# A change to a kernel

A Trainium2 kernel in raw Bass. Each change is traced through the code before it is run; then its result is given, and at the end why.

## The inputs

From the reference program:

~~~python
kernel_name = 'mk_xattn_seq_d4_seqx_r4_5b8101'
~~~

The reference program's inputs, by name, type and shape:

~~~text
x: float32 [32, 128, 256]
ctx_1024: float32 [32, 128, 256]
mask_SxS2_ik0: int32 [128, 128]
mask_Bx1x1xS2_if1: int32 [32, 1, 1, 128]
L0_xattn_Wq1: float32 [16, 256, 16]
L0_xattn_Wk1: float32 [16, 256, 16]
L0_xattn_Wv1: float32 [16, 256, 16]
L0_xattn_Wq2: float32 [16, 256, 16]
L0_xattn_Wk2: float32 [16, 256, 16]
L0_xattn_Wv2: float32 [16, 256, 16]
L0_xattn_ln1_g: float32 [256]
L0_xattn_ln1_b: float32 [256]
L0_xattn_ln2_g: float32 [256]
L0_xattn_ln2_b: float32 [256]
L0_xattn_ln3_g: float32 [256]
L0_xattn_ln3_b: float32 [256]
L0_xattn_fc1_w: float32 [256, 256]
L0_xattn_fc1_b: float32 [256]
L0_xattn_fc2_w: float32 [256, 256]
L0_xattn_fc2_b: float32 [256]
L1_xattn_self_wq: float32 [256, 256]
L1_xattn_self_bq: float32 [256]
L1_xattn_self_wk: float32 [256, 256]
L1_xattn_self_bk: float32 [256]
L1_xattn_self_wv: float32 [256, 256]
L1_xattn_self_bv: float32 [256]
L1_xattn_self_wo: float32 [256, 256]
L1_xattn_self_bo: float32 [256]
L1_xattn_cross_wq: float32 [256, 256]
L1_xattn_cross_bq: float32 [256]
L1_xattn_cross_wk: float32 [256, 256]
L1_xattn_cross_bk: float32 [256]
L1_xattn_cross_wv: float32 [256, 256]
L1_xattn_cross_bv: float32 [256]
L1_xattn_cross_wo: float32 [256, 256]
L1_xattn_cross_bo: float32 [256]
L1_xattn_ff_w1: float32 [256, 1024]
L1_xattn_ff_b1: float32 [1024]
L1_xattn_ff_w2: float32 [1024, 256]
L1_xattn_ff_b2: float32 [256]
L1_xattn_n1_g: float32 [256]
L1_xattn_n1_b: float32 [256]
L1_xattn_n2_g: float32 [256]
L1_xattn_n2_b: float32 [256]
L1_xattn_n3_g: float32 [256]
L1_xattn_n3_b: float32 [256]
L2_xattn_Wq: float32 [256, 1024]
L2_xattn_bq: float32 [1024]
L2_xattn_Wk: float32 [256, 1024]
L2_xattn_bk: float32 [1024]
L2_xattn_Wv: float32 [256, 1024]
L2_xattn_bv: float32 [1024]
L2_xattn_Wo: float32 [1024, 256]
L2_xattn_bo: float32 [256]
L2_xattn_gamma: float32 [256]
L2_xattn_beta: float32 [256]
L3_xattn_W_qkv: float32 [768, 256]
L3_xattn_b_qkv: float32 [768]
L3_xattn_W_o: float32 [256, 256]
L3_xattn_b_o: float32 [256]
L3_xattn_ln_gamma: float32 [256]
L3_xattn_ln_beta: float32 [256]
~~~

## The kernel

This version passes the check below. Parts that the changes do not touch are left out, as marked.

~~~python
from contextlib import ExitStack
import numpy as np
import concourse.bass as bass
from concourse import mybir
ALU = mybir.AluOpType
ACT = mybir.ActivationFunctionType
AX_X = mybir.AxisListType.X
F32 = mybir.dt.float32
F32R = mybir.dt.float32r
BF16 = mybir.dt.bfloat16
I32 = mybir.dt.int32
P = 128
BATCH, SEQ, D, HEADS = 32, 128, 256, 16
# ... lines 14 to 16 left out
STREAMS = 4
ROUNDS = BATCH // STREAMS
ATTS = 6
HU = HEADS // 2
# ... lines 21 to 23 left out
WIDE = 4
MASKED_BY_LENGTH = (0, 1)
# ... lines 26 to 30 left out
COLUMN_BIASES = [("f0", FF0), ("q2", D), ("k2", D), ("q3", D), ("k3", D), ("f1", FF1),
# ... lines 32 to 47 left out
CB_AT, CB_COLS = offsets(COLUMN_BIASES, lambda n: n // P)
ROW_AT, ROW_COLS = offsets(ROWS)
CONSTS = [("ident", P), ("causal", P), ("khead", 4), ("qhead", HU), ("iota", P)]
C_AT, C_COLS = offsets(CONSTS)
LN_OF = {("att", 0): "ln0", ("att", 1): "ln1", ("ff", 1): "lnf", ("att", 2): "ln2", ("att", 3): "ln3",
         ("ff", 3): "lnh", ("att", 4): "ln4", ("att", 5): "ln5"}
XT_AFTER = [None, ("att", 0), ("att", 1), ("ff", 1), ("att", 2), ("att", 3), ("ff", 3), ("att", 4)]
XT_FOR_ATT = [0, 1, 3, 4, 6, 7]
def make_order():
    extra = {}
# ... lines 58 to 65 stand in the diff
        2: [(3, 0, "E1"), (3, 1, "E2"), (3, 2, "E3"), (5, 0, "K"), (5, 1, "XT", 4), (6, 0, "Q"), (7, 0, "V")],
        3: [(3, 0, "E1"), (3, 1, "E2"), (3, 2, "E3"), (4, 1, "XT", 5), (4, 2, "F1", 0), (4, 2, "F1", 1), (5, 1, "F2"),
            (5, 2, "K", 0), (6, 0, "K", 1), (6, 1, "XT", 6), (6, 2, "Q", 0), (6, 2, "Q", 1), (7, 0, "V", 0),
            (7, 1, "V", 1)],
        4: [(3, 0, "E3"), (5, 0, "K"), (5, 1, "XT", 7), (6, 0, "Q"), (7, 0, "V")],
        5: [(3, 0, "E1"), (3, 1, "E2"), (3, 2, "E3")],
    }
    for s in range(STREAMS):
        for a, pieces in plan.items():
            for step, slot, kind, *c in pieces:
                b = a + (kind in ("K", "Q", "V", "L"))
                put(8 * a + 2 * s + step, slot, kind, *((s,) if kind in ("CT", "CM") else (c[0], s) if kind == "XT"
                    else (b, s, c[0] if c else 0)))
# ... lines 79 to 84 stand in the diff
        out += [("S", n + 1)] * live(n + 1)
        out += [("PV", n - 1, 0)] * live(n - 1)
        out += extra.pop((n, 1), [])
        out += [("PV", n - 1, 1)] * live(n - 1)
        out += extra.pop((n, 2), [])
# ... lines 90 to 95 stand in the diff
    return n // (2 * STREAMS), n // 2 % STREAMS, n % 2
# ... lines 97 to 106 stand in the diff
    return [(after[n[:2]], n[2]) for n in norms() if n[:2] in after], after
INDEX = {
    "tile": [it for it in ORDER if it[0] in BY_ACT | BY_DVE],
    "tile_act": [it for it in ORDER if it[0] in BY_ACT],
    "tile_dve": [it for it in ORDER if it[0] in BY_DVE],
    "unit": [it[1] for it in ORDER if it[0] == "S"],
    "half": [it[1:] for it in ORDER if it[0] == "PV"],
    "ctx": [it[1] for it in ORDER if it[0] == "PV" and it[2] == 1 and (it[1] % 2 == 1 or unit(it[1])[0] == WIDE)],
    "e1": [it[1:] for it in ORDER if it[0] == "E1"],
    "residual": [it[1:3] for it in ORDER if it[0] == "E1" and it[1] in (0, 1)],
    "norm": norms(),
    "xb": xb_pieces()[0],
    "length": [it[1:] for it in ORDER if it[0] == "L"],
    "k_narrow": [it[1:3] for it in ORDER if it[0] == "K" and it[1] != WIDE],
    "q_narrow": [it[1:3] for it in ORDER if it[0] == "Q" and it[1] != WIDE],
    "q0": [it[1:3] for it in ORDER if it[0] == "Q" and it[1] in MASKED_BY_LENGTH],
    "stream": list(range(STREAMS)),
    "wide": [n for n in range(UNITS) if unit(n)[0] == WIDE],
}
COUNT = {k: len(v) for k, v in INDEX.items()}
AT = {k: {key: i for i, key in enumerate(v)} for k, v in INDEX.items()}
XB_AFTER = xb_pieces()[1]
def build(nc, x, ctx_in, mask_ss, mask_bs, weights, col_bias, row_vec, consts, out):
    with ExitStack() as stack:
        def sb(name, shape, dt=F32):
            return stack.enter_context(nc.sbuf_tensor(name, shape, dt))
        def sem(name):
            return stack.enter_context(nc.semaphore(name))
        W = sb("W", [P, W_COLS])
# ... lines 136 to 148 stand in the diff
        x_in, c_in = per_stream("x_in", [P, D]), per_stream("c_in", [P, D])
        X, XB = per_stream("X", [P, D]), per_stream("XB", [P, D])
        XT, CT = per_stream("XT", [P, D]), per_stream("CT", [P, D])
        seen0, seen1 = per_stream("seen0_", [P, 1]), per_stream("seen1_", [P, 1])
        mask_rows_i, mask_rows_b = per_pair("mask_bs_i", [64, P], I32), per_pair("mask_bs_b", [64, P], BF16)
        mask_row = [slice(32 * (s % 2), 32 * (s % 2) + 1) for s in range(STREAMS)]
        mask_bs_i = [mask_rows_i[s // 2][mask_row[s], :] for s in range(STREAMS)]
        mask_bs_b = [mask_rows_b[s // 2][mask_row[s], :] for s in range(STREAMS)]
        def wide_and_parts(name, cols, parts):
            offset = nc.sbuf_base
            return sb(name, [P, cols]), [nc.alloc_sbuf_tensor_at(part, [P, n], F32R, offset=offset + 4 * at)[:, :]
                                         for part, at, n in parts]
        QT, KT, Qall, Qhigh, Qlow, Kspread = [], [], [], [], [], []
        for i in range(2):
            q, parts = wide_and_parts(f"QT{i}", 8 * P, [(f"Qhigh{i}_0", 0, D), (f"Qhigh{i}_1", D, D), (f"Qlow{i}", 2 * D, D)])
            QT, Qall, Qhigh, Qlow = QT + [q], Qall + [q[:, 3 * D:4 * D]], Qhigh + [parts[0:2]], Qlow + [parts[2]]
            k, parts = wide_and_parts(f"KT{i}", 2 * 8 * P, [(f"Kspread{i}_{u}", u * 8 * P, 8 * P) for u in range(2)])
            KT, Kspread = KT + [k], Kspread + [parts]
        Kall, Kparts = sb("Kall", [P, D]), [sb(f"Kparts{u}", [P, D]) for u in range(2)]
        V16, V64 = per_pair("V16_", [P, HEADS, 32]), per_pair("V64_", [P, HEADS * DK2])
        OT, O, OnT = per_pair("OT", [P, 8 * P]), per_pair("O", [P, D]), per_pair("OnT", [P, D])
        KTp, CmT = [v[:, 0:D] for v in V64], [v[:, D:2 * D] for v in V64]
        LB = [v[0:HU, 2 * D:2 * D + HU * P // 2].bitcast(BF16) for v in V64]
        q0 = per_pair("q0_", [P, 2, HU])
        rsum = per_pair("rsum", [P, HEADS])
        Pr = per_pair("Pr", [P, HU * P])
        PT = per_pair("PT", [P, 4 * P])
# ... lines 176 to 182 stand in the diff
        SC = [ps("SC0", 1024), ps("SC1", 1024)]
        OTp = ps("OTp", 512)
        M = [ps(f"M{i}", 512) for i in range(3)]
        w_in = {name: sem(f"w_{name}") for name, _ in WEIGHTS}
        rows_in, rows_late_in, cols_in, consts_in, masks_in = (sem("rows_in"), sem("rows_late_in"), sem("cols_in"),
                                                               sem("consts_in"), sem("masks_in"))
        m_loaded, mask_done = [sem(f"m_loaded{s}") for s in range(STREAMS)], sem("mask_done")
        x_loaded, c_loaded, stored = ([sem(f"x_loaded{s}") for s in range(STREAMS)],
                                      [sem(f"c_loaded{s}") for s in range(STREAMS)],
                                      [sem(f"stored{s}") for s in range(STREAMS)])
        ready_dve, ready_act = sem("ready_dve"), sem("ready_act")
        cols_scaled = sem("cols_scaled")
        scores = sem("scores")
        context = sem("context")
        tile_full = sem("tile_full")
        tile_act = sem("tile_act")
        tile_dve = sem("tile_dve")
        probs = sem("probs")
# ... lines 201 to 214 stand in the diff
        wide_sum, wide_rec, wide_norm = sem("wide_sum"), sem("wide_rec"), sem("wide_norm")
        def weight(name, k, a, b):
            n = dict(WEIGHTS)[name]
# ... lines 218 to 224 stand in the diff
            def wait_nth(s, kind, i):
                assert s in from_one
                eng.wait_ge(s, r * COUNT[kind] + (max(i + 1, 0) + 1))
# ... lines 228 to 238 stand in the diff
        @block.sync
        def _(sp):
            def load(r, s):
                sp.dma_start(x_in[s][:, :], x[r * STREAMS + s, :, :]).then_inc(x_loaded[s], 16)
                sp.dma_start(c_in[s][:, :], ctx_in[r * STREAMS + s, :, :]).then_inc(c_loaded[s], 16)
# ... lines 244 to 248 left out
            for s in range(STREAMS):
                sp.sem_inc(stored[s], 16)
            sp.dma_start(Pr[0][:, 0:C_COLS], consts[:, :]).then_inc(consts_in, 16)
            load(0, 0)
            for name in ("k0", "q0", "v0"):
# ... lines 254 to 257 left out
            sp.dma_start(RV[:, 0:early], row_vec[0:1, 0:early].to_broadcast([P, early])).then_inc(rows_in, 16)
            sp.dma_start(CB[:, :], col_bias[:, :]).then_inc(cols_in, 16)
# ... lines 260 to 262 left out
            sp.dma_start(RV[:, early:ROW_COLS],
                         row_vec[0:1, early:ROW_COLS].to_broadcast([P, ROW_COLS - early])).then_inc(rows_late_in, 16)
            for name, _n in WEIGHTS[8:]:
                load_weight(name)
            def store(r, s):
                value = sp.to_reg(r * COUNT["norm"] + (AT["norm"][("att", 5, s)] + 1))
                sp.wait_ge(consts_in, 16)
                sp.wait_ge(normed, value)
                sp.dma_start(out[r * STREAMS + s, :, :], X[s][:, :]).then_inc(stored[s], 16)
            with sp.Fori(1, ROUNDS) as r:
                for s in range(STREAMS):
                    value = sp.to_reg((r - 1) * STREAMS + (s + 1))
                    sp.wait_ge(consts_in, 16)
                    sp.wait_ge(cm_done, value)
# ... lines 277 to 284 left out
        def _(pe):
            pe.wait_ge(ready_act, 1)
            pe.wait_ge(ready_dve, 1)
            with pe.Fori(0, ROUNDS) as r:
                wait, wait_nth = waiter(pe, r)
                def free_tile(it):
                    i = AT["tile"][it]
                    if i >= len(M):
                        old = INDEX["tile"][i - len(M)]
                        if old[0] in BY_ACT:
                            wait(tile_act, "tile_act", old)
                        else:
                            wait(tile_dve, "tile_dve", old)
                    else:
                        wait_nth(tile_act, "tile_act", -1)
                        wait_nth(tile_dve, "tile_dve", -1)
# ... lines 301 to 320 left out
                for it in ORDER:
# ... lines 322 to 324 left out
                    if kind == "XT":
# ... lines 326 to 329 left out
                        else:
                            wait(normed, "norm", (*XT_AFTER[j], s))
                            src = X[s]
                        turn(tile_of(it), src, KC).then_inc(tile_full, 1)
                    elif kind == "CT":
                        s = it[1]
                        pe.wait_ge(c_loaded[s], r * 16 + 16)
                        turn(tile_of(it), c_in[s], KC).then_inc(tile_full, 1)
                    elif kind == "CM":
                        s = it[1]
                        wait(cm_done, "stream", s)
                        turn(tile_of(it), O[s % 2], KC).then_inc(tile_full, 1)
                    elif kind in ("K", "V"):
                        _, a, s, c = it
                        if a in (0, 2):
                            wait(tile_act, "tile_act", ("XT", XT_FOR_ATT[a], s))
                            src = XT[s]
                        elif a == 1:
                            wait(tile_act, "tile_act", ("CM", s))
                            src = CmT[s % 2]
                        else:
                            wait(tile_act, "tile_act", ("CT", s))
# ... lines 352 to 356 left out
                    elif kind == "Q":
                        _, a, s, c = it
                        wait(tile_act, "tile_act", ("XT", XT_FOR_ATT[a], s))
                        by_weight(it, f"q{a}", XT[s], 4 if a == WIDE else 2, 4 * c)
                    elif kind == "L":
                        _, a, s, c = it
                        wait(q0_done, "q0", (a, s))
                        wait(tile_dve, "tile_dve", ("K", a, s, 0))
                        pe.matmul(tile_of(it)[0:HU, 0:P], q0[s % 2][:, c, :], KTp[s % 2][:, c * P:(c + 1) * P],
                                  start=True, stop=True).then_inc(tile_full, 1)
                    elif kind == "S":
                        n = it[1]
                        a, s, c = unit(n)
                        wait_nth(probs, "unit", n - 2)
                        q, k, sc = QT[s % 2], KT[s % 2], SC[c]
                        if a == WIDE:
                            wait(tile_act, "tile_act", ("Q", a, s, c))
                            wait(tile_dve, "tile_dve", ("K", a, s, c))
                            for j in range(HU):
                                rows, cols = 64 * (j % 2), (4 * c + j // 2) * P
                                at = (4 * (j % 2) + j // 2) * P
                                last = pe.matmul(sc[:, at:at + P], q[rows:rows + 64, cols:cols + P],
                                                 k[rows:rows + 64, cols:cols + P], start=True, stop=True,
                                                 skip_group_check=True)
                            last.then_inc(scores, 1)
# ... lines 382 to 389 stand in the diff
                            rows = slice(64 * u, 64 * u + 64)
                            parts = Kspread[s % 2][u]
                            terms = [(Qhigh[s % 2][u][:, c * P:(c + 1) * P], parts[:, c * 512:(c + 1) * 512]),
                                     (Qlow[s % 2][rows, c * P:(c + 1) * P], parts[rows, c * 512:(c + 1) * 512])]
                            heads = lambda mask: mask.unsqueeze(1).to_broadcast([mask.shape[0], 4, P])
                            if a == 0:
                                terms.append((ident_b[:, :], heads(causal_b[:, :])))
                            if a in MASKED_BY_LENGTH:
                                terms.append((ones_b[0:HU, :], LB[c][:, u * 512:(u + 1) * 512]))
                            if a == 2:
                                terms.append((ident_b[:, :], heads(mask_ss_b[:, :])))
                            if a == 3:
                                wait(mask_done, "stream", s)
                                terms.append((ones_b[mask_row[s], :], heads(mask_bs_b[s])))
                            last = product(sc[:, u * 512:(u + 1) * 512], *zip(*terms))
                        last.then_inc(scores, 1)
                    elif kind == "T":
                        _, n, u = it
                        if unit(n)[0] == WIDE:
                            wait(wide_norm, "wide", n)
                        else:
                            wait(probs, "unit", n)
                        turn(tile_of(it), Pr[n % 2][:, u * 512:(u + 1) * 512], 4).then_inc(tile_full, 1)
                    elif kind == "PV":
                        _, n, u = it
                        a, s, c = unit(n)
                        wait(tile_act, "tile_act", ("T", n, u))
                        if c == 0 and u == 0 or a == WIDE:
                            if n == 0:
                                wait_nth(context_out, "ctx", -1)
                            else:
                                before = [m for m in INDEX["ctx"] if m < n][-1]
                                wait(context_out, "ctx", before)
                        if n % 2 == 0 and u == 0 or a == WIDE:
                            wait(tile_dve, "tile_dve", ("V", a, s, c if a == WIDE else 0))
# ... lines 425 to 437 left out
                    elif kind == "E1":
                        _, a, s, _c = it
                        wait(context_out, "ctx", 8 * a + 2 * s + 1)
                        turn(tile_of(it), OT[s % 2], 4).then_inc(tile_full, 1)
                    elif kind == "E2":
                        _, a, s, _c = it
                        wait(tile_dve, "tile_dve", ("E1", a, s, 0))
                        turn(tile_of(it), O[s % 2], KC).then_inc(tile_full, 1)
                    elif kind == "E3":
                        _, a, s, _c = it
                        if a == WIDE:
                            wait(context_out, "ctx", 8 * a + 2 * s + 1)
                            by_tokens(it, f"o{a}", OT[s % 2], D, chunks=HEADS * DK2 // P)
                        else:
                            wait(tile_act, "tile_act", ("E2", a, s, 0))
                            by_tokens(it, f"o{a}", OnT[s % 2], D)
                    elif kind == "F1":
                        _, a, s, c = it
                        wait(tile_act, "tile_act", ("XT", 2 if a == 1 else 5, s))
# ... lines 457 to 460 left out
                    elif kind == "F2":
                        _, a, s, _c = it
                        wait(tile_act, "tile_act", ("F1", a, s, 0 if a == 1 else 1))
                        by_tokens(it, "g0" if a == 1 else "g1", QT[s % 2], D, chunks=(FF0 if a == 1 else FF1) // P)
        @block.scalar
        def _(act):
# ... lines 467 to 470 left out
            act.sem_inc(tile_act, 1)
            act.sem_inc(probs, 1)
            act.sem_inc(context_out, 1)
# ... lines 474 to 476 left out
            with act.Fori(0, ROUNDS) as r:
                wait, wait_nth = waiter(act, r)
                for it in ORDER:
# ... lines 480 to 482 left out
                    if kind == "XT":
                        s = it[2]
                        act.activation(XT[s][:, :], tile_of(it)[:, 0:D], ACT.Copy).then_inc(tile_act, 1)
                    elif kind == "CT":
                        act.activation(CT[it[1]][:, :], tile_of(it)[:, 0:D], ACT.Copy).then_inc(tile_act, 1)
                    elif kind == "CM":
                        act.activation(CmT[it[1] % 2], tile_of(it)[:, 0:D], ACT.Copy).then_inc(tile_act, 1)
                    elif kind == "E2":
                        act.activation(OnT[it[2] % 2][:, :], tile_of(it)[:, 0:D], ACT.Copy).then_inc(tile_act, 1)
                    elif kind == "Q":
                        _, a, s, c = it
                        scale = float(width(a)) ** -0.5
                        if a == WIDE:
# ... lines 496 to 500 left out
                            last.then_inc(tile_act, 1)
# ... lines 502 to 510 left out
                        last.then_inc(tile_act, 1)
                        wait(tile_act, "tile_act", it)
# ... lines 513 to 520 left out
                    elif kind == "F1":
                        _, a, s, c = it
# ... lines 523 to 527 left out
                        last.then_inc(tile_act, 1)
                    elif kind == "A":
# ... lines 530 to 534 left out
                        last.then_inc(probs, 1)
                    elif kind == "T":
                        act.activation(PT[it[2]][:, :], tile_of(it)[:, :], ACT.Copy).then_inc(tile_act, 1)
                    elif kind == "PV" and it[2] == 1 and it[1] in AT["ctx"]:
                        n = it[1]
                        a, s, c = unit(n)
                        wait(context, "half", (n, 1))
                        if a == WIDE:
                            for e in range(4):
                                b = CB_AT[f"v{a}"] + 4 * c + e
                                last = act.activation(OT[s % 2][:, (4 * c + e) * P:(4 * c + e + 1) * P],
                                                      OTp[:, e * P:(e + 1) * P], ACT.Identity, bias=CB[:, b:b + 1])
                        else:
                            last = act.activation(OT[s % 2][:, 0:512], OTp[:, :], ACT.Copy)
                        last.then_inc(context_out, 1)
        @block.vector
        def _(dve):
            dve.wait_ge(consts_in, 16)
            for dst, name, rows, n in ((khead, "khead", P, 4), (qhead, "qhead", P, HU), (iota, "iota", HU, P)):
                dve.tensor_copy(dst[:, :], Pr[0][0:rows, C_AT[name]:C_AT[name] + n])
            dve.wait_ge(ready_act, 1)
            dve.memset(ones_b[:, :], 1.0)
            dve.memset(half[:, :], -0.5)
            dve.wait_ge(masks_in, 16)
            dve.tensor_scalar(mask_ss_b[:, :], PT[0][:, 0:P].bitcast(I32), 0.0, -BIG, ALU.is_equal, ALU.mult)
            for i in range(2):
                dve.memset(V16[i][:, :, DK:DK + 1], 1.0)
                last = dve.memset(V16[i][:, :, DK + 1:32], 0.0)
            last.then_inc(ready_dve, 1)
            dve.sem_inc(tile_dve, 1)
            dve.wait_ge(rows_in, 16)
            dve.wait_ge(cols_in, 16)
            for name, n in COLUMN_BIASES:
                if name[0] == "q":
                    b = CB[:, CB_AT[name]:CB_AT[name] + n // P]
                    last = dve.tensor_scalar(b, b, float(width(int(name[1]))) ** -0.5, None, ALU.mult)
            last.then_inc(cols_scaled, 1)
            with dve.Fori(0, ROUNDS) as r:
                wait, wait_nth = waiter(dve, r)
                def norm(what, a, s):
                    key, y = (what, a, s), O[s % 2]
                    name = LN_OF[(what, a)]
                    dve.bn_stats(stats[:, :], y[:, :]).then_inc(stats_done, 1)
                    value = dve.to_reg(r * COUNT["norm"] + (AT["norm"][key] + 1))
                    dve.wait_ge(rows_in, 16)
                    dve.wait_ge(stats_done, value)
                    dve.bn_aggr(mv[:, :], stats[:, :]).then_inc(var_done, 1)
                    wait(var_done, "norm", key)
                    i = AT["norm"][key] % 2
# ... lines 584 to 600 stand in the diff
                                          apply_absolute_value=True).then_inc(abs0, 1)
                        wait(abs0, "stream", s)
                        dve.tensor_scalar(seen0[s][:, :], absmax[:, :], 0.0, None, ALU.is_gt).then_inc(seen0_done, 1)
# ... lines 604 to 630 stand in the diff
                        last.then_inc(k_high, 1)
                        wait(k_high, "k_narrow", (a, s))
                        for u in range(2):
# ... lines 634 to 656 stand in the diff
                        else:
                            src = tile_of(it)[:, 0:D].rearrange("p (h d) -> p h d", d=DK)
                            dst = V16[s % 2][:, :, 0:DK]
                            if a in (0, 1):
                                last = dve.tensor_copy(dst, src)
                            else:
                                if a == 2 and s == 0:
                                    dve.wait_ge(rows_late_in, 16)
                                last = dve.tensor_tensor(dst, src, row(f"v{a}").rearrange("p (h d) -> p h d", d=DK),
                                                         ALU.add)
                        last.then_inc(tile_dve, 1)
# ... lines 668 to 687 stand in the diff
                        i = n % 2
                        dve.tensor_reduce(nmax[i][:, :], SC[i][:, :].rearrange("p (h t) -> p h t", t=P), AX_X, ALU.max,
                                          negate=True).then_inc(maxima, 1)
                    elif kind == "A" and unit(it[1])[0] == WIDE:
                        n = it[1]
                        i = n % 2
                        wait(probs, "unit", n)
                        dve.tensor_reduce(wsum[i][:, :], Pr[i][:, :].rearrange("p (h t) -> p h t", t=P), AX_X,
                                          ALU.add).then_inc(wide_sum, 1)
                        wait(wide_sum, "wide", n)
                        dve.reciprocal(wrec[i][:, :], wsum[i][:, :]).then_inc(wide_rec, 1)
                    elif kind == "E1":
                        _, a, s, _c = it
# ... lines 701 to 706 stand in the diff
                            if a == 0:
                                wait(seen0_done, "stream", s)
                            else:
                                wait(seen1_done, "stream", s)
                            dve.tensor_scalar(rec[:, :], rec[:, :], (seen0, seen1)[a][s][:, 0:1], None,
                                              ALU.mult).then_inc(recip_masked, 1)
                            wait(recip_masked, "residual", (a, s))
# ... lines 714 to 743 stand in the diff
                                                     in1=XB[s][:, :], op0=ALU.mult, op1=ALU.add).then_inc(tile_dve, 1)
# ... lines 745 to 757 stand in the diff
                    key = (what, a, s)
                    i = AT["norm"][key] % 2
                    wait(eps_done, "norm", key)
                    pool.tensor_tensor(rstd[i][:, :], rstd[i][:, :], half[:, :], ALU.pow).then_inc(rstd_done, 1)
                    if (what, a) not in XB_AFTER:
                        return
                    name = XB_AFTER[(what, a)]
                    wait(normed, "norm", key)
                    if name == "g0":
                        pool.tensor_tensor(XB[s][:, :], row("g0"), seen0[s][:, 0:1].to_broadcast([P, D]),
                                           ALU.mult).then_inc(xb_half, 1)
                        wait(xb_half, "stream", s)
                        pool.tensor_tensor(XB[s][:, :], XB[s][:, :], X[s][:, :], ALU.add).then_inc(xb_done, 1)
                    else:
                        if name == "o2" and s == 0:
                            pool.wait_ge(rows_late_in, 16)
                        pool.tensor_tensor(XB[s][:, :], X[s][:, :], row(name), ALU.add).then_inc(xb_done, 1)
                for it in ORDER:
                    kind = it[0]
                    if kind == "A" and unit(it[1])[0] == WIDE:
                        n = it[1]
                        i = n % 2
                        wait(wide_rec, "wide", n)
                        p = Pr[i][:, :].rearrange("p (h t) -> p h t", t=P)
                        pool.tensor_tensor(p, p, wrec[i][:, :].unsqueeze(2).to_broadcast([P, HU, P]),
                                           ALU.mult).then_inc(wide_norm, 1)
# ... lines 784 to 790 stand in the diff
                        after_norm("att", it[1], it[2])
                    elif kind == "F2":
                        after_norm("ff", it[1], it[2])
def shape_constants():
    c = np.zeros((P, C_COLS), np.float32)
    p = np.arange(P)[:, None]
    t = np.arange(P)[None, :]
    c[:, C_AT["ident"]:][:, :P] = p == t
    c[:, C_AT["causal"]:][:, :P] = np.where(t > p, -BIG, 0.0)
    c[:, C_AT["khead"]:][:, :4] = p % 64 // DK == np.arange(4)[None, :]
    c[:, C_AT["qhead"]:][:, :HU] = p // DK == np.arange(HU)[None, :]
    c[:, C_AT["iota"]:][:, :P] = t
    return c
def kernel(**inputs):
# ... lines 805 to 810 left out
    w = {
        "q0": heads_last(v[L0 + "Wq1"]), "k0": heads_last(v[L0 + "Wk1"]), "v0": heads_last(v[L0 + "Wv1"]),
# ... lines 813 to 847 left out
~~~

## The check

Each version is built for the chip and then run in the instruction-level simulator with its race detector on. The run must end, and the outputs must be finite and agree with the reference within bounds. A version can fail by a data race, a semaphore race, a deadlock, NaN or inf, wrong values, a read of memory that it has not written, or a refusal by the build. The simulator fills memory that was never written with NaN and refuses most reads of bytes that still belong to an earlier tile.

## Change 1, to the kernel above

~~~diff
--- before.py
+++ after.py
@@ -58,8 +58,8 @@
     def put(step, slot, *item):
         extra.setdefault((step, slot), []).append(item)
     plan = {
-        -1: [(4, 0, "XT", 0), (4, 0, "CT"), (5, 0, "K"), (5, 1, "Q"), (6, 0, "L", 0), (6, 2, "L", 1), (7, 0, "V")],
-        0: [(3, 0, "E1"), (4, 0, "XT", 1), (4, 0, "CM"), (5, 0, "K"), (5, 1, "Q"), (6, 0, "L", 0), (6, 2, "L", 1),
+        -1: [(4, 0, "XT", 0), (4, 0, "CT"), (5, 0, "K"), (5, 1, "Q"), (6, 1, "L", 0), (7, 1, "L", 1), (7, 0, "V")],
+        0: [(3, 0, "E1"), (4, 0, "XT", 1), (4, 0, "CM"), (5, 0, "K"), (5, 1, "Q"), (6, 1, "L", 0), (7, 1, "L", 1),
             (7, 0, "V")],
         1: [(3, 0, "E1"), (4, 0, "XT", 2), (4, 2, "F1", 0), (5, 0, "F2"), (6, 0, "XT", 3), (6, 1, "K"), (6, 2, "Q"),
             (7, 0, "V")],
@@ -79,6 +79,7 @@
     out = []
     for n in range(-4, UNITS + 4):
         live = lambda m: 0 <= m < UNITS
+        out.append(("STEP", n))
         out += [("T", n - 1, 0), ("T", n - 1, 1)] * live(n - 1)
         out += extra.pop((n, 0), [])
         out += [("A", n)] * live(n)
@@ -90,6 +91,28 @@
     assert not extra, extra
     return out
 ORDER = make_order()
+def is_norm(it):
+    return it[0] == "E1" and it[1] in (0, 1) or it[0] in ("E3", "F2")
+def make_dve_order():
+    def in_turn(rest):
+        norms = [it for it, _ in rest if is_norm(it)]
+        others = [r for r in rest if not is_norm(r[0])]
+        first = [(norms[0], "rest"), *others, (norms[0], "end")] if norms else others
+        return first + [(it, part) for it in norms[1:] for part in ("rest", "end")]
+    out, rest = [], []
+    for it in ORDER:
+        kind = it[0]
+        if kind == "STEP":
+            out, rest = out + in_turn(rest), []
+        elif kind == "S":
+            out, rest = out + [(it, "first")] + in_turn(rest), []
+        elif kind == "A":
+            rest.append((it, "rest"))
+        else:
+            out.append((it, "first"))
+            rest.append((it, "rest"))
+    return out + in_turn(rest)
+DVE_ORDER = make_dve_order()
 BY_ACT = {"T", "XT", "CT", "CM", "Q", "E2", "F1"}
 BY_DVE = {"K", "V", "L", "E1", "E3", "F2"}
 def unit(n):
@@ -97,10 +120,8 @@
 def norms():
     out = []
     for it in ORDER:
-        if it[0] == "E1" and it[1] in (0, 1) or it[0] == "E3":
-            out.append(("att", it[1], it[2]))
-        elif it[0] == "F2":
-            out.append(("ff", it[1], it[2]))
+        if is_norm(it):
+            out.append(("ff" if it[0] == "F2" else "att", it[1], it[2]))
     return out
 def xb_pieces():
     after = {("ff", 1): "o2", ("att", 2): "o3", ("ff", 3): "o4", ("att", 4): "o5", ("att", 1): "g0", ("att", 3): "g1"}
@@ -136,13 +157,13 @@
         RV = sb("RV", [P, ROW_COLS])
         CB = sb("CB", [P, CB_COLS])
         ident = sb("ident", [P, P])
+        half = sb("half", [P, 1])
         ident_b = sb("ident_b", [P, P], BF16)
         causal_b = sb("causal_b", [P, P], BF16)
         khead = sb("khead", [P, 4])
         qhead = sb("qhead", [P, HU])
         iota = sb("iota", [HU, P])
         ones_b = sb("ones_b", [64, P], BF16)
-        half = sb("half", [P, 1])
         mask_ss_b = sb("mask_ss_b", [P, P], BF16)
         per_stream = lambda name, shape, dt=F32: [sb(f"{name}{s}", shape, dt) for s in range(STREAMS)]
         per_pair = lambda name, shape, dt=F32: [sb(f"{name}{i}", shape, dt) for i in range(2)]
@@ -176,7 +197,7 @@
         nmax = per_pair("nmax", [P, HU])
         wsum, wrec = per_pair("wsum", [P, HU]), per_pair("wrec", [P, HU])
         stats, mv, rstd, xc = sb("stats", [P, 6]), sb("mv", [P, 2]), per_pair("rstd", [P, 1]), sb("xc", [P, D])
-        ne, cnt, crec, lval, lrow = (sb("ne", [HU, P]), sb("cnt", [HU, 1]), sb("crec", [HU, 1]), sb("lval", [HU, 1]),
+        ne, cnt, crec, lval, lrow = (per_pair("ne", [HU, P]), sb("cnt", [HU, 1]), sb("crec", [HU, 1]), sb("lval", [HU, 1]),
                                      sb("lrow", [HU, P], BF16))
         absmax = sb("absmax", [P, 1])
         ps = lambda name, n: stack.enter_context(nc.psum_tensor(name, [P, n], F32))
@@ -201,14 +222,13 @@
         context_out = sem("context_out")
         maxima = sem("maxima")
         q_high, q_low, q_twice = sem("q_high"), sem("q_low"), sem("q_twice")
-        k_all, k_high, k_low, k_spread0, k_spread1 = (sem("k_all"), sem("k_high"), sem("k_low"),
-                                                      sem("k_spread0"), sem("k_spread1"))
+        k_high, k_low, k_spread = sem("k_high"), sem("k_low"), sem("k_spread")
         q0_done = sem("q0_done")
         len_cnt, len_rec, len_val, len_row, len_mask = (sem("len_cnt"), sem("len_rec"),
                                                                 sem("len_val"), sem("len_row"), sem("len_mask"))
         recip_done, recip_masked = sem("recip_done"), sem("recip_masked")
-        summed, stats_done, var_done, eps_done, centred, normed = (sem("summed"), sem("stats_done"), sem("var_done"),
-                                                         sem("eps_done"), sem("centred"), sem("normed"))
+        summed, stats_done, var_done, eps_done, centred, normed = (
+            sem("summed"), sem("stats_done"), sem("var_done"), sem("eps_done"), sem("centred"), sem("normed"))
         rstd_done, xb_half, xb_done = sem("rstd_done"), sem("xb_half"), sem("xb_done")
         abs0, seen0_done, abs1, seen1_done, cm_done = (sem("abs0"), sem("seen0_done"), sem("abs1"), sem("seen1_done"),
                                                        sem("cm_done"))
@@ -218,7 +238,7 @@
             return W[:, W_AT[name] + k * n + a:W_AT[name] + k * n + b]
         def row(name, n=D, at=0):
             return RV[:, ROW_AT[name] + at:ROW_AT[name] + at + n]
-        from_one = (tile_act, probs, context_out, tile_dve, k_spread1)
+        from_one = (tile_act, probs, context_out, tile_dve, k_spread, len_mask)
         def waiter(eng, r):
             def wait(s, kind, key):
                 eng.wait_ge(s, r * COUNT[kind] + (AT[kind][key] + 1 + (s in from_one)))
@@ -228,11 +248,6 @@
             return wait, wait_nth
         def tile_of(it):
             return M[AT["tile"][it] % len(M)]
-        def spread(eng, s, u):
-            return eng.tensor_tensor(Kspread[s % 2][u].rearrange("p (c e t) -> p c e t", e=4, t=P),
-                                     Kparts[u][:, :].rearrange("p (c t) -> p c t", t=P).unsqueeze(2)
-                                     .to_broadcast([P, 2, 4, P]),
-                                     khead[:, :].unsqueeze(1).unsqueeze(3).to_broadcast([P, 2, 4, P]), ALU.mult)
         def width(a):
             return DK2 if a == WIDE else DK
         block = stack.enter_context(nc.Block())
@@ -382,8 +397,7 @@
                             continue
                         wait(q_low, "q_narrow", (a, s))
                         wait(q_twice, "q_narrow", (a, s))
-                        wait(k_spread0, "k_narrow", (a, s))
-                        wait(k_spread1, "k_narrow", (a, s))
+                        wait(k_spread, "k_narrow", (a, s))
                         if a in MASKED_BY_LENGTH:
                             wait(len_mask, "length", (a, s, c))
                         for u in range(2):
@@ -584,17 +598,43 @@
                     dve.tensor_scalar(rstd[i][:, :], mv[:, 1:2], EPS, None, ALU.add).then_inc(eps_done, 1)
                     dve.scalar_tensor_tensor(out=xc[:, :], in0=y[:, :], scalar=mv[:, 0:1], in1=row(name + "g"),
                                              op0=ALU.subtract, op1=ALU.mult).then_inc(centred, 1)
+                def norm_end(what, a, s):
+                    key, i = (what, a, s), AT["norm"][(what, a, s)] % 2
+                    name = LN_OF[(what, a)]
                     wait(centred, "norm", key)
                     wait(rstd_done, "norm", key)
                     if (what, a) == ("att", 0):
                         dve.wait_ge(stored[s], r * 16 + 16)
                     dve.scalar_tensor_tensor(out=X[s][:, :], in0=xc[:, :], scalar=rstd[i][:, 0:1],
                                              in1=row(name + "b"), op0=ALU.mult, op1=ALU.add).then_inc(normed, 1)
-                for it in ORDER:
+                def e1_rest(it):
+                    _, a, s, _c = it
+                    if a in (0, 1):
+                        wait(tile_dve, "tile_dve", it)
+                        dve.tensor_tensor(O[s % 2][:, :], O[s % 2][:, :], (x_in if a == 0 else X)[s][:, :],
+                                          ALU.add).then_inc(summed, 1)
+                        wait(summed, "residual", (a, s))
+                        norm("att", a, s)
+                def mask_context(s):
+                    wait(normed, "norm", ("att", 0, s))
+                    dve.tensor_reduce(absmax[:, :], X[s][:, :], AX_X, ALU.max,
+                                      apply_absolute_value=True).then_inc(abs1, 1)
+                    wait(abs1, "stream", s)
+                    dve.tensor_scalar(seen1[s][:, :], absmax[:, :], 0.0, None, ALU.is_gt).then_inc(seen1_done, 1)
+                    wait(seen1_done, "stream", s)
+                    dve.wait_ge(c_loaded[s], r * 16 + 16)
+                    dve.tensor_scalar(O[s % 2][:, :], c_in[s][:, :], seen1[s][:, 0:1], None,
+                                      ALU.mult).then_inc(cm_done, 1)
+                for it, part in DVE_ORDER:
                     kind = it[0]
-                    if kind in BY_DVE:
+                    if kind in BY_DVE and part == "first":
                         wait(tile_full, "tile", it)
-                    if kind == "XT" and it[1] == 0:
+                    if part == "end":
+                        norm_end("ff" if kind == "F2" else "att", it[1], it[2])
+                        if kind == "E1" and it[1] == 0:
+                            mask_context(it[2])
+                        continue
+                    if kind == "XT" and it[1] == 0 and part == "rest":
                         s = it[2]
                         dve.wait_ge(x_loaded[s], r * 16 + 16)
                         dve.tensor_reduce(absmax[:, :], x_in[s][:, :], AX_X, ALU.max,
@@ -604,27 +644,30 @@
                         dve.wait_ge(m_loaded[s], r * 16 + 16)
                         dve.tensor_scalar(mask_bs_b[s], mask_bs_i[s], 0.0, -BIG, ALU.is_equal,
                                           ALU.mult).then_inc(mask_done, 1)
-                    elif kind == "K":
+                    elif kind == "K" and it[1] == WIDE and part == "first":
                         _, a, s, c = it
                         t = tile_of(it)
-                        if a == WIDE:
-                            b = CB_AT[f"k{a}"] + 4 * c
-                            last = dve.tensor_tensor(KT[s % 2][:, c * 512:(c + 1) * 512].rearrange("p (j t) -> p j t", t=P),
-                                                     t[:, :].rearrange("p (j t) -> p j t", t=P),
-                                                     CB[:, b:b + 4].unsqueeze(2).to_broadcast([P, 4, P]), ALU.add)
+                        b = CB_AT[f"k{a}"] + 4 * c
+                        last = dve.tensor_tensor(KT[s % 2][:, c * 512:(c + 1) * 512].rearrange("p (j t) -> p j t", t=P),
+                                                 t[:, :].rearrange("p (j t) -> p j t", t=P),
+                                                 CB[:, b:b + 4].unsqueeze(2).to_broadcast([P, 4, P]), ALU.add)
+                        last.then_inc(tile_dve, 1)
+                    elif kind == "K" and it[1] != WIDE:
+                        _, a, s, c = it
+                        t = tile_of(it)
+                        k = KTp[s % 2] if a in (0, 1) else Kall[:, :]
+                        if part == "first":
+                            if a in (0, 1):
+                                last = dve.tensor_copy(k, t[:, 0:D])
+                            else:
+                                b = CB_AT[f"k{a}"]
+                                last = dve.tensor_tensor(k.rearrange("p (j t) -> p j t", t=P),
+                                                         t[:, 0:D].rearrange("p (j t) -> p j t", t=P),
+                                                         CB[:, b:b + 2].unsqueeze(2).to_broadcast([P, 2, P]), ALU.add)
                             last.then_inc(tile_dve, 1)
                             continue
-                        if a in (0, 1):
-                            k = KTp[s % 2]
-                            dve.tensor_copy(k, t[:, 0:D]).then_inc(tile_dve, 1)
-                        else:
-                            k, b = Kall[:, :], CB_AT[f"k{a}"]
-                            dve.tensor_tensor(k.rearrange("p (j t) -> p j t", t=P),
-                                              t[:, 0:D].rearrange("p (j t) -> p j t", t=P),
-                                              CB[:, b:b + 2].unsqueeze(2).to_broadcast([P, 2, P]),
-                                              ALU.add).then_inc(tile_dve, 1)
                         wait(tile_dve, "tile_dve", it)
-                        wait_nth(k_spread1, "k_narrow", AT["k_narrow"][(a, s)] - 1)
+                        wait_nth(k_spread, "k_narrow", AT["k_narrow"][(a, s)] - 1)
                         own, other = (slice(0, 64), slice(64, P)), (slice(64, P), slice(0, 64))
                         for u in range(2):
                             last = dve.tensor_copy(Kparts[u][own[u], :].bitcast(F32R), k[own[u], :])
@@ -634,23 +677,22 @@
                             last = dve.tensor_tensor(Kparts[u][other[u], :].bitcast(F32R), k[own[u], :],
                                                      Kparts[u][own[u], :], ALU.subtract)
                         last.then_inc(k_low, 1)
-                        wait(k_low, "k_narrow", (a, s))
-                        spread(dve, s, 0).then_inc(k_spread0, 1)
-                    elif kind == "Q" and it[1] != WIDE:
+                    elif kind == "Q" and it[1] in MASKED_BY_LENGTH and part == "first":
                         _, a, s, c = it
                         wait(tile_act, "tile_act", it)
                         first = Qall[s % 2].rearrange("p (c t) -> p c t", t=P)[:, :, 0:1]
-                        if a in MASKED_BY_LENGTH:
-                            dve.tensor_tensor(q0[s % 2][:, :, :], first.to_broadcast([P, 2, HU]),
-                                              qhead[:, :].unsqueeze(1).to_broadcast([P, 2, HU]),
-                                              ALU.mult).then_inc(q0_done, 1)
+                        dve.tensor_tensor(q0[s % 2][:, :, :], first.to_broadcast([P, 2, HU]),
+                                          qhead[:, :].unsqueeze(1).to_broadcast([P, 2, HU]),
+                                          ALU.mult).then_inc(q0_done, 1)
+                    elif kind == "Q" and it[1] != WIDE and part == "rest":
+                        _, a, s, c = it
                         wait(q_high, "q_narrow", (a, s))
                         for u in range(2):
                             rows = slice(64 * u, 64 * u + 64)
                             last = dve.tensor_tensor(Qlow[s % 2][rows, :], Qall[s % 2][rows, :],
                                                      Qhigh[s % 2][u][rows, :].bitcast(F32), ALU.subtract)
                         last.then_inc(q_low, 1)
-                    elif kind == "V":
+                    elif kind == "V" and part == "first":
                         _, a, s, c = it
                         if a == WIDE:
                             last = dve.tensor_copy(V64[s % 2][:, 512 * c:512 * (c + 1)], tile_of(it)[:, :])
@@ -668,20 +710,20 @@
                     elif kind == "L":
                         _, a, s, c = it
                         key = (a, s, c)
-                        dve.tensor_scalar(ne[:, :], tile_of(it)[0:HU, 0:P], 0.0, None, ALU.not_equal).then_inc(tile_dve, 1)
+                        if part == "first":
+                            dve.tensor_scalar(ne[c][:, :], tile_of(it)[0:HU, 0:P], 0.0, None,
+                                              ALU.not_equal).then_inc(tile_dve, 1)
+                            continue
                         wait(tile_dve, "tile_dve", it)
-                        dve.tensor_reduce(cnt[:, :], ne[:, :], AX_X, ALU.add).then_inc(len_cnt, 1)
+                        dve.tensor_reduce(cnt[:, :], ne[c][:, :], AX_X, ALU.add).then_inc(len_cnt, 1)
                         wait(len_cnt, "length", key)
                         dve.reciprocal(crec[:, :], cnt[:, :]).then_inc(len_rec, 1)
                         wait(len_rec, "length", key)
                         dve.tensor_scalar(lval[:, :], crec[:, :], cnt[:, 0:1], -BIG, ALU.mult, ALU.mult).then_inc(len_val, 1)
                         wait(len_val, "length", key)
+                        wait_nth(len_mask, "length", AT["length"][key] - 1)
                         dve.tensor_scalar(lrow[:, :], iota[:, :], cnt[:, 0:1], lval[:, 0:1], ALU.is_ge,
                                           ALU.mult).then_inc(len_row, 1)
-                        wait(len_row, "length", key)
-                        dve.tensor_tensor(LB[c].rearrange("p (h t) -> p h t", t=P),
-                                          ident[0:HU, 0:HU].unsqueeze(2).to_broadcast([HU, HU, P]),
-                                          lrow[:, :].unsqueeze(1).to_broadcast([HU, HU, P]), ALU.mult).then_inc(len_mask, 1)
                     elif kind == "S":
                         n = it[1]
                         wait(scores, "unit", n)
@@ -701,6 +743,9 @@
                         t = tile_of(it)[:, :].rearrange("p (h d) -> p h d", d=32)
                         rec = rsum[s % 2]
                         key = (a, s, 0)
+                        if part == "rest":
+                            e1_rest(it)
+                            continue
                         dve.reciprocal(rec[:, :].unsqueeze(2), t[:, :, DK:DK + 1]).then_inc(recip_done, 1)
                         wait(recip_done, "e1", key)
                         if a in (0, 1):
@@ -714,30 +759,20 @@
                         dve.tensor_tensor(O[s % 2][:, :].rearrange("p (h d) -> p h d", d=DK), t[:, :, 0:DK],
                                           rec[:, :].unsqueeze(2).to_broadcast([P, HEADS, DK]), ALU.mult)\
                            .then_inc(tile_dve, 1)
-                        if a in (0, 1):
-                            wait(tile_dve, "tile_dve", it)
-                            dve.tensor_tensor(O[s % 2][:, :], O[s % 2][:, :], (x_in if a == 0 else X)[s][:, :],
-                                              ALU.add).then_inc(summed, 1)
-                            wait(summed, "residual", (a, s))
-                            norm("att", a, s)
-                        if a == 0:
-                            wait(normed, "norm", ("att", 0, s))
-                            dve.tensor_reduce(absmax[:, :], X[s][:, :], AX_X, ALU.max,
-                                              apply_absolute_value=True).then_inc(abs1, 1)
-                            wait(abs1, "stream", s)
-                            dve.tensor_scalar(seen1[s][:, :], absmax[:, :], 0.0, None, ALU.is_gt).then_inc(seen1_done, 1)
-                            wait(seen1_done, "stream", s)
-                            dve.wait_ge(c_loaded[s], r * 16 + 16)
-                            dve.tensor_scalar(O[s % 2][:, :], c_in[s][:, :], seen1[s][:, 0:1], None,
-                                              ALU.mult).then_inc(cm_done, 1)
                     elif kind == "E3":
                         _, a, s, _c = it
+                        if part == "rest":
+                            wait(tile_dve, "tile_dve", it)
+                            norm("att", a, s)
+                            continue
                         wait(xb_done, "xb", (f"o{a}", s))
                         dve.tensor_tensor(O[s % 2][:, :], tile_of(it)[:, 0:D], XB[s][:, :], ALU.add).then_inc(tile_dve, 1)
-                        wait(tile_dve, "tile_dve", it)
-                        norm("att", a, s)
                     elif kind == "F2":
                         _, a, s, _c = it
+                        if part == "rest":
+                            wait(tile_dve, "tile_dve", it)
+                            norm("ff", a, s)
+                            continue
                         wait(xb_done, "xb", ("g0" if a == 1 else "g1", s))
                         if a == 1:
                             dve.scalar_tensor_tensor(out=O[s % 2][:, :], in0=tile_of(it)[:, 0:D], scalar=seen0[s][:, 0:1],
@@ -745,13 +780,12 @@
                         else:
                             dve.tensor_tensor(O[s % 2][:, :], tile_of(it)[:, 0:D], XB[s][:, :],
                                               ALU.add).then_inc(tile_dve, 1)
-                        wait(tile_dve, "tile_dve", it)
-                        norm("ff", a, s)
         @block.gpsimd
         def _(pool):
             pool.wait_ge(ready_dve, 1)
             pool.wait_ge(rows_in, 16)
-            pool.sem_inc(k_spread1, 1)
+            pool.sem_inc(k_spread, 1)
+            pool.sem_inc(len_mask, 1)
             with pool.Fori(0, ROUNDS) as r:
                 wait, wait_nth = waiter(pool, r)
                 def after_norm(what, a, s):
@@ -784,7 +818,18 @@
                     elif kind == "K" and it[1] != WIDE:
                         _, a, s, c = it
                         wait(k_low, "k_narrow", (a, s))
-                        spread(pool, s, 1).then_inc(k_spread1, 1)
+                        for u in range(2):
+                            last = pool.tensor_tensor(
+                                Kspread[s % 2][u].rearrange("p (c e t) -> p c e t", e=4, t=P),
+                                Kparts[u][:, :].rearrange("p (c t) -> p c t", t=P).unsqueeze(2).to_broadcast([P, 2, 4, P]),
+                                khead[:, :].unsqueeze(1).unsqueeze(3).to_broadcast([P, 2, 4, P]), ALU.mult)
+                        last.then_inc(k_spread, 1)
+                    elif kind == "L":
+                        _, a, s, c = it
+                        wait(len_row, "length", (a, s, c))
+                        pool.tensor_tensor(LB[c].rearrange("p (h t) -> p h t", t=P),
+                                           ident[0:HU, 0:HU].unsqueeze(2).to_broadcast([HU, HU, P]),
+                                           lrow[:, :].unsqueeze(1).to_broadcast([HU, HU, P]), ALU.mult).then_inc(len_mask, 1)
                     elif kind == "E1" and it[1] in (0, 1):
                         after_norm("att", it[1], it[2])
                     elif kind == "E3":
~~~

### Trace

1. The diff, hunk by hunk.
- Plan: `L 0` moves from slot (6,0) to (6,1), `L 1` from (6,2) to (7,1).
- `ORDER` gains `("STEP", n)`.
- `DVE_ORDER` splits items into "first", "rest", "end"; rests flush at `S` and `STEP`.
- `norms()` uses `is_norm`.
- `half` moves up in SBUF; `ne` becomes a pair.
- `k_spread0/1` merge into `k_spread`; `len_mask` joins `from_one`; `spread` is removed.
- PE waits on `k_spread` alone.
- DVE: `norm_end`, `e1_rest`, `mask_context` split off; K, Q, L, E1, E3, F2 split; V runs at "first".
- Pool: preloads `len_mask`, writes both `Kspread` halves and `LB[c]`.

2. One step of `ORDER`: STEP, T T, slot 0, A(n), S(n+1), PV(n-1,0), slot 1, PV(n-1,1), slot 2. DVE emits slot-0 firsts, `S` first, slot-0 and A rests, slot-1 and slot-2 firsts, then at STEP their rests. Global step is `8a+2s+step`.

3. Do any branches fire twice? `S` enters only as "first", `A` only as "rest". `L`, E1, E3, F2 `continue` on one part. For E1 with a≥2, `e1_rest` emits nothing and `is_norm` gives no "end". `Q` narrow: q0 at first, Qlow at rest, once each. `STEP` matches no printed branch; lines 322-324 and 480-482 are left out. Increment counts are unchanged.

4. Semaphore values. `len_mask` starts at 1; `wait_nth(len_mask, "length", AT-1)` asks `r*16 + AT + 1`. With 16 L items per round: r=0, AT=0 asks 1 (preload); AT=5 asks 6, pool's fifth `LB` write; r=1, AT=0 asks 17, the last write of round 0. So `lrow` is rewritten only after pool read it. PE's `wait(len_mask…)` asks `AT+2`, matching. `k_spread` works as `k_spread1` did, now after both halves.

5. Does the later `L 1` deadlock? For a=0 entry, s=0: step 7 holds V in slot 0, S(8), then L(1,0,1) in slot 1. S(8) needs length (1,0,0), put at (6,1), rest flushed at STEP 7. S(9) in step 8 needs (1,0,1), rest flushed at STEP 8, which waits only on VectorE's own results and pool. Pool's earlier items (K at step 7, slot 0, whose rest follows S(8) first) are reachable. Neither wait closes a cycle.

6. `LB` aliases `V64[c][0:8, 512:1024]`, picked by c, not stream. Against S readers: `LB[0]` for stream s is written after STEP 8a+2s+7; its previous reader S(8a+2s+6) was awaited by DVE's `wait(scores…)` in step 8a+2s+5. `LB[1]`'s previous reader S(8a+2s+7) was awaited in step +6. Both are ordered through `len_row`.

7. `LB` against the wide attention's `V64`: V(4,s,1) writes `V64[s%2][:, 512:1024]` at steps 31..37, and PV reads it by step 40. The L writes fall at steps -2..13; DVE passes `tile_full` waits for later PE items before the next round's `len_row`. PE read the last `LB` at S(15), long before step 31. Ordered.

8. Moved L matmul against `KTp[s%2]`: L(1,0,1) at (7,1) reads `KTp[0]`; next writer is K(1,2) at step 9, after DVE awaited L's `tile_full`. `q0[0]` next written at Q(1,2), step (9,1). Fine. `ne[c]`: first and rest alternate per c on DVE with `len_cnt` between.

9. Deferred K rest with the single `Kall`. K(2,s) at (14+2s,1), K(3,s) at (21+2s,0). Step 20 has K(2,3) in slot 1, rest at STEP 21, before K(3,0) first. The reads of `Kall` end with `k_low`, but `wait(k_low…)` left DVE; the next `Kall` writer at (21,0) follows the subtract with just the Q rest between. Step 20 slots 1-2 hold K(2,3), E2(2,0)... precisely: E1(2,·) fall at 19, 21; step 20 has K(2,3), Q(2,3) only besides slot 0. At STEP 21: K rest, then Q rest (`wait q_high`, Qlow), then step 21 slot 0 firsts: E1(2,1) or K(3,0). `put` runs s outermost, so K(3,0) (s=0) precedes E1(2,1). K(3,0) first waits only on `tile_full`, then writes `Kall`.

10. Is that write ordered after the subtract reading `k[own[u], :]`? In the passing code DVE itself waited `k_low` before anything later. Now only pool waits. An indirect path: PE raises `tile_full` for K(3,0) at (21,0), after T(20,·), which waits `probs` 20, after S(20), issued in step 19. S(22), which needs `k_spread` of (2,3), comes in step 21 after slot 0. K(3,0) needs CT and `free_tile`: three tiles back is Q(2,3), freed by ACT. None depends on `k_low` (2,3). DVE waits between: `q_high` (ACT) only. So a write-after-read on one engine has no semaphore. The Trainium skill, PSUM page, states VectorE's queue is strict FIFO; its VectorE page warns only about read-after-write. The passing code also rewrites `xc`/`mv`/`lrow`-like tiles behind waits on later DVE results, so the detector's treatment of a bare same-engine WAR is not shown; the passing `nmax` and setup are inconclusive. Suspicion stays open at moderate weight.

11. `Kspread` writes on pool against PE. `Kspread[s%2]` aliases `KT[s%2]`; pool already wrote half 1 behind `k_low`; half 0 has the same previous readers, S two streams earlier, awaited by DVE before `k_low`. The wide K writes into `KT` by DVE: K(4,0,0) at (29,2) writes `KT[0]`; prior use (3,2) units 28, 29, S(29) in step 28, awaited. The float32r output on pool matches the earlier `spread(pool, s, 1)` operand form; all pool operands are SBUF, `LB` bf16 on partitions 0-7.

12. Deferred norms on shared `O[s%2]`, `xc`, `mv`. `in_turn` keeps rest→end per norm, so `xc` is not overwritten early. Step 13 slot 0: F2(1,0) (s=0, `O[0]`), E1(1,1) (`O[1]`), K(1,... none): distinct pairs. Step 15: F2(1,1) `O[1]`, E1(1,2) `O[0]`, V(2,0). Step 11: E1(1,0) `O[0]` with K(1,3). Step 19 onward: E1(2,0) at (19,0), E2 (19,1), E3 (19,2) writes `O[0]`, rest at STEP 20; F2(1,3) at (19,0) uses `O[1]`, rest before. Step 29: E1(3,1) `O[1]` slot 0, F2(3,0) slot 1 `O[0]`, E3(3,1) slot 2 `O[1]`. No pair collides. CM(s) at step 4+2s waits `cm_done`, raised after S first of step 3+2s; PE's S precedes CM. Step 3 E1(0,0), and next writer of `O[0]` is E1(0,2) at 7, whose `tile_full` follows CM.

13. Norm order and `absmax`. `normed` counts follow ORDER since norms keep their order in each flush; pool's `after_norm` order matches, and pool items between (K, L, wide A) have their rests in `others`, before "end", which waits `rstd_done`. Step 35: E3(4,·) slot 0 then A wide: rest, A, end; pool runs `after_norm`, which waits `normed` for `("att",4)` before A's `wide_norm`; DVE's A waits `probs` and its own `wide_sum`, so end is reached. `absmax` reuse stays behind waits on later VectorE results, such as `tile_dve` in the K rest, and behind `seen1_done` in `mask_context`. q rest drops `tile_act` but waits `q_high`, raised after ACT's own wait.

14. Weighing. No deadlock, count mismatch or illegal operand appears; SBUF grows by 512 bytes per partition. The riskiest access is the `Kall` write at K(3,0) after the unawaited subtract, closed only by VectorE's in-order queue; `lrow` is closed by `wait_nth(len_mask…)`. The forecast leans to a pass, with a data race as the likeliest failure.

Verdict before the run: it passes the check (chance of passing: 57 in 100).

### Result

The version failed with a data race.

~~~text
RaceCondition: Single-core race (core 0)
WRITE(Kall) without proper synchronization with prior op READ(Kall) which is DVE instruction #344, but this WRITE is only synchronized with DVE instructions through #343.
Prior Instruction I-6868 : DVE TensorTensor wait:S[k_high]>=R[DVE_tmp_6862] out=[dt.float32r@Kparts0_set+16384:[[256, 64], [1, 256]]] in=[dt.float32@Kall_set:[[256, 64], [1, 256]], dt.float32@Kparts0_set:[[256, 64], [1, 256]]] op=AluOpType.subtract 
Current Instruction I-6876 : DVE TensorTensor wait:S[tile_full]>=R[DVE_tmp_6873] out=[dt.float32@Kall_set:[[256, 128], [1, 256]]] in=[dt.float32@M1_set:[[512, 128], [1, 256]], dt.float32@CB_set+8:[[46, 128], [1, 2], [0, 128]]] op=AluOpType.add  update:S[tile_dve]++1
~~~

## Trying a fix

Steps 9 and 10 found it. I-6868 (#344) is the `u = 0` subtract into `Kparts0`, likely of K(2,3); I-6876, likely K(3,0), rewrites `Kall` after only `tile_full`, covered through #343. The vector engine's removed `wait(k_low, ...)` must stand before each `Kall` write.

~~~diff
--- before.py
+++ after.py
@@ -662,4 +662,5 @@
                             else:
                                 b = CB_AT[f"k{a}"]
+                                wait(k_low, "k_narrow", INDEX["k_narrow"][AT["k_narrow"][(a, s)] - 1])
                                 last = dve.tensor_tensor(k.rearrange("p (j t) -> p j t", t=P),
                                                          t[:, 0:D].rearrange("p (j t) -> p j t", t=P),
~~~

The new wait counts the previous narrow K's last subtract, so both reads of `Kall` precede the write. Its rest part is always emitted earlier, as at STEP 21 before K(3,0), so no deadlock follows; `k_low` starts at zero and `wait` adds no preload. `KTp` is already covered through `k_spread`. No space is added. The remaining risk is a second race among the split norm or length parts, hidden so far, though their tiles appear ordered by existing waits. Chance of passing: 80 in 100.

The patched version passed the check.

The pass confirms that waiting on `k_low` before the `Kall` write removes the reported race; the patched version was not run on a chip. The patch cures it and keeps every part of the change. It gives up only VectorE's freedom to start that write before the previous subtracts end. "must stand before each `Kall` write" is too strong: by the printed plan the hand-over from K(2,3) to K(3,0) needs it, while VectorE's later waits already order the other rewrites.

## Why change 1 failed

The deciding rule comes from the message: a write after a read on VectorE needs a semaphore path or an explicit drain; queue order does not count. In the passing kernel VectorE's own `wait(k_low, "k_narrow", (a, s))`, placed ahead of `spread(dve, s, 0)`, also protected the single `Kall`.

The Trainium skill, "PSUM — Partial Sum Buffer", calls the VectorE queue strict FIFO, which is weaker than the message's demand; chip harm is unclear (not run).

The trace in hindsight. Step 10 stated the missing path: "a write-after-read on one engine has no semaphore". Step 14 then relied on it being "closed only by VectorE's in-order queue". That assumed issue order counts as synchronisation for the detector.

The printed code gave a hint the other way. The printed VectorE pairs in which one instruction reads what the one just before it wrote wait on the engine's own semaphore (`stats_done`, `var_done`, `k_high`, `len_cnt`). Those pairs are reads after writes, so they show only that the kernel does not trust queue order there; they do not settle the case of a write after a read. With the indirect paths ruled out in step 10, they still made a data race the better forecast.

Step 10's remark on "`xc`/`mv`/`lrow`-like tiles" traced no case. Step 9 omitted V(2,3) from (21,0); it follows K(3,0) and changes nothing. The counts in step 4 hold on recount. The patched version passed, so the check found no second fault behind this one.

To carry over. When work moves to another engine and takes a wait along, check which buffers that wait also guarded on the old engine, at the point where two uses lie closest (here the hand-over between attentions). If no semaphore path leads from the last read to the next write, and no explicit drain stands between them, forecast a race from this checker even when both run on VectorE.
